# A change to a kernel

A Trainium2 kernel in raw Bass. Each change is traced through the code before it is run; then its result is given, and at the end why.

## The inputs

From the reference program:

~~~python
kernel_name = 'mk_dlrm_tower_d1_rec_r8_0af57e'
~~~

The reference program's inputs, by name, type and shape:

~~~text
r_bottom_mlp_out: float32 [2048, 128]
ids: int32 [2048, 27]
tbl_0: float32 [1000, 128]
tbl_1: float32 [12500, 128]
tbl_2: float32 [1250, 128]
tbl_3: float32 [125000, 128]
tbl_4: float32 [1000, 128]
tbl_5: float32 [12500, 128]
tbl_6: float32 [1250, 128]
tbl_7: float32 [1250, 128]
tbl_8: float32 [1000, 128]
tbl_9: float32 [12500, 128]
tbl_10: float32 [12500, 128]
tbl_11: float32 [12500, 128]
tbl_12: float32 [1000, 128]
tbl_13: float32 [1250, 128]
tbl_14: float32 [1000, 128]
tbl_15: float32 [1000, 128]
tbl_16: float32 [12500, 128]
tbl_17: float32 [12500, 128]
tbl_18: float32 [1250, 128]
tbl_19: float32 [12500, 128]
tbl_20: float32 [1250, 128]
tbl_21: float32 [1250, 128]
tbl_22: float32 [1250, 128]
tbl_23: float32 [1000, 128]
tbl_24: float32 [1250, 128]
tbl_25: float32 [1250, 128]
tbl_26: float32 [1000, 128]
W_top1: float32 [607, 512]
b_top1: float32 [512]
W_top2: float32 [512, 256]
b_top2: float32 [256]
W_top3: float32 [256, 1]
~~~

## The kernel

This version passes the check below.

~~~python
import concourse.bass as bass
from concourse import mybir
from contextlib import ExitStack
B = 2048
F = 27
D = 128
VOCAB = [1000, 12500, 1250, 125000, 1000, 12500, 1250, 1250, 1000, 12500, 12500, 12500, 1000, 1250,
         1000, 1000, 12500, 12500, 1250, 12500, 1250, 1250, 1250, 1000, 1250, 1250, 1000]
N1, N2 = 512, 256
PAIRS = F * (F - 1) // 2
ROWS = 125
SMALLEST = [f for f in range(F) if VOCAB[f] == 8 * ROWS]
NEXT = [f for f in range(F) if VOCAB[f] == 10 * ROWS]
HOT_TABLES = SMALLEST[:4] + NEXT[:1] + SMALLEST[4:6] + NEXT[1:2] + SMALLEST[6:]
HOT = len(HOT_TABLES)
GATHERED_TABLES = [f for f in range(F) if f not in HOT_TABLES]
GATHERED = len(GATHERED_TABLES)
ORDER = HOT_TABLES + GATHERED_TABLES
CHUNKS = [VOCAB[f] // ROWS for f in HOT_TABLES]
HALF = 128
HALVES = B // HALF
TILE = 2 * HALF
WINDOW = 4
WIDE = WINDOW * HALF
OWN = [[(0, 1)], [(2, 3), (4,)], [(5, 6), (7,)], [(8, 9)]]
PARTS = 2
MASKS = 5
SLOTS = 2
STAGES = 3
PAD = 32
PACK = 2
GRAM_ROWS = (PACK - 1) * PAD + F - 1
COLUMNS = 64
STRIPS = 128 // COLUMNS
STRIP = 16
SET = STRIPS * STRIP
SETS = HALF // SET
X_CHUNKS = 3
WEIGHT_LOADS = 6 + X_CHUNKS
SPLIT = 112
Y_COLUMNS = 32
Y_STRIPS = 128 // Y_COLUMNS
def spread(count, most):
    n = -(-count // most)
    sizes = [count // n + (i < count % n) for i in range(n)]
    return [(sum(sizes[:i]), size) for i, size in enumerate(sizes)]
GROUPS = spread(GATHERED, 4)
NG = len(GROUPS)
RING = 2 * NG
BLOCKS = [(F - X_CHUNKS - 3 * r, F - 1 - 3 * r) for r in range(-(-(F - 1) // X_CHUNKS))]
BLOCK_ROW = [sum(n for _, n in BLOCKS[:r]) for r in range(len(BLOCKS))]
X_ROWS = [sum(n for i, n in BLOCKS if i + c > 0) for c in range(X_CHUNKS)]
assert max(X_ROWS) <= 128
LAST = HALVES - 1
TILES = HALVES // 2
UNITS = TILES + 1
BANKS = 3
def used(n, b):
    return (n - b + BANKS - 1) // BANKS
LOOKUPS = [(ks, 0, m + 1) for m in range(WINDOW) for ks in OWN[m] if len(ks) == 2]
FRONT = len(LOOKUPS)
AFTER = []
for h in range(LAST):
    AFTER.append([len(LOOKUPS) + i for i in range(len(OWN[h % WINDOW]))])
    LOOKUPS += [(ks, h + 1, min(WINDOW, LAST - h)) for ks in OWN[h % WINDOW]]
ENTRIES = [CHUNKS[ks[0]] * len(ks) // 2 for ks, _, _ in LOOKUPS]
def entries_to(n):
    return sum(ENTRIES[:n])
def owner(entry):
    return max(n for n in range(len(LOOKUPS)) if entries_to(n) <= entry)
def lookup_fills(n):
    return [("lookup", n, k) for k in LOOKUPS[n][0]]
LATE = {ks[0]: m for m in range(WINDOW) for ks in OWN[m] if len(ks) == 1}
SPLITS = [k for k in range(HOT) if k not in LATE] + list(LATE)
EXTRA = [[k for k, m in LATE.items() if h <= m] for h in range(max(LATE.values()) + 1)]
EXTRA_IDS = [(h, k) for h, ks in enumerate(EXTRA) for k in ks]
def groups_of(h):
    return range(NG + (h < len(EXTRA)))
FRONT_ORDER = [("lookup", 0), ("lookup", 1), ("transpose", 0, 0), ("transpose", 0, 1), ("lookup", 2),
               ("transpose", 0, 2), ("transpose", 0, 3), ("transpose", 0, 4), ("transpose", 0, 5), ("lookup", 3)]
assert FRONT == 4 and NG == 5
FILLS = []
for what in FRONT_ORDER:
    FILLS += lookup_fills(what[1]) if what[0] == "lookup" else [what]
FRONT_FILLS = len(FILLS)
for h in range(HALVES):
    if h > 0:
        FILLS += [("transpose", h, g) for g in groups_of(h)]
    if h < LAST:
        for n in AFTER[h]:
            FILLS += lookup_fills(n)
NUMBER = {what: n for n, what in enumerate(FILLS)}
def transpose_fill(h, g):
    return NUMBER["transpose", h, g]
def lookup_fill(n, k):
    return NUMBER["lookup", n, k]
def on_scalar(fill):
    return fill < FRONT_FILLS or fill % 2 == 1
def unit_columns(u):
    if u < TILES - 1:
        return u % 2, 0, TILE
    return (TILES - 1) % 2, (u - TILES + 1) * HALF, HALF
def build(nc, tables, idx_d, hot_ids_d, bottom_d, w1_d, wa_d, wb_d, b1_d, w2_d, b2_d, w3_d, ident_d, rowid_d, out_d):
    fp32, i32 = mybir.dt.float32, mybir.dt.int32
    f32r = mybir.dt.float32r
    ALU = mybir.AluOpType
    ACT = mybir.ActivationFunctionType
    ctx = ExitStack()
    with ctx:
        def sb(name, shape, dt):
            return ctx.enter_context(nc.sbuf_tensor(name, shape, dt))
        def ps(name, shape):
            return ctx.enter_context(nc.psum_tensor(name, shape, fp32))
        def sem(name):
            return ctx.enter_context(nc.semaphore(name))
        idx = sb("idx", [128, HALVES * GATHERED + len(EXTRA_IDS)], i32)
        rows = sb("rows", [128, 2, GATHERED * D], fp32)
        eT = sb("eT", [128, HALF, PAD], fp32)
        eH = sb("eH", [128, HOT, WIDE], fp32)
        pairs = sb("pairs", [128, (F - 1) * HALF], fp32)
        x = sb("x", [128, 2, 2, X_CHUNKS * HALF], fp32)
        bottom = sb("bottom", [128, 2, TILE], fp32)
        parts = [sb(f"parts{k}", [128, PARTS, CHUNKS[k] * D], f32r) for k in range(HOT)]
        mask = sb("mask", [128, MASKS, 2 * WIDE], f32r)
        hot_i = sb("hot_i", [128, SLOTS, 2 * WIDE], i32)
        rowid = sb("rowid", [128, 8 + 10], fp32)
        ident = sb("ident", [128, 128], fp32)
        w1 = sb("w1", [128, X_CHUNKS + 1, N1], fp32)
        w2 = sb("w2", [128, N1 // 128, N2], fp32)
        w3 = sb("w3", [128, N2 // 128, Y_COLUMNS], fp32)
        b1 = sb("b1", [128, N1 // 128], fp32)
        b2 = sb("b2", [128, N2 // 128], fp32)
        h1 = sb("h1", [128, N1 // 128, TILE], fp32)
        wb = h1[:, 0:N1 // TILE, :].rearrange("p m s -> p (m s)")
        h2 = sb("h2", [128, N2 // 128, TILE], fp32)
        y = sb("y", [128, TILE // Y_STRIPS], fp32)
        col_bank = [ps(f"col_bank{b}", [128, 512]) for b in range(BANKS)]
        gram_bank = [ps(f"gram_bank{b}", [128, STRIP // PACK, 32 * PACK]) for b in range(BANKS)]
        mlp_bank = [ps(f"mlp_bank{b}", [128, 2, TILE]) for b in range(2)]
        extra_gathered = [sem(f"extra_gathered{h}") for h in range(len(EXTRA))]
        idx_loaded = sem("idx_loaded")
        gathered = [sem(f"gathered{s}") for s in range(RING)]
        rowid_loaded = sem("rowid_loaded")
        ident_loaded = sem("ident_loaded")
        weights_loaded = sem("weights_loaded")
        w1_summed = sem("w1_summed")
        pads_cleared = sem("pads_cleared")
        table_loaded = [sem(f"table_loaded{s}") for s in range(STAGES)]
        high_made = sem("high_made")
        low_made = sem("low_made")
        hot_ids_loaded = [sem(f"hot_ids_loaded{s}") for s in range(SLOTS)]
        masks_made = sem("masks_made")
        masks_used = sem("masks_used")
        col_full = [sem(f"col_full{b}") for b in range(BANKS)]
        col_copied = [sem(f"col_copied{b}") for b in range(BANKS)]
        hot_copied = sem("hot_copied")
        gram_full = [sem(f"gram_full{b}") for b in range(BANKS)]
        gram_copied = [sem(f"gram_copied{b}") for b in range(BANKS)]
        x_loaded = [sem(f"x_loaded{p}") for p in range(2)]
        last_x_loaded = sem("last_x_loaded")
        bottom_loaded = [sem(f"bottom_loaded{p}") for p in range(2)]
        l1_full = sem("l1_full")
        h1_made = sem("h1_made")
        l2_full = sem("l2_full")
        h2_made = sem("h2_made")
        l3_full = sem("l3_full")
        y_made = sem("y_made")
        y_stored = sem("y_stored")
        def rows_of(h, g):
            first, size = GROUPS[g]
            return rows[:, h % 2, first * D:(first + size) * D]
        def stage_of(k):
            at = SPLITS.index(k) % STAGES * 8 * D
            return pairs[:, at:at + CHUNKS[k] * D]
        def extra_row(h, k):
            at = (h % 2 * len(LATE) + list(LATE).index(k)) * D
            return h1[:, 2:4, :].rearrange("p m s -> p (m s)")[:, at:at + D]
        def row_of(k, c):
            at = c if CHUNKS[k] == 8 else 8 + c
            return rowid[0:ROWS, at:at + 1]
        def gathered_count(h, g):
            n = h * NG + g
            return 16 * sum(GROUPS[k % NG][1] for k in range(n % RING, n + 1, RING))
        def transposed(h, g):
            n = transpose_fill(h, g)
            if g == NG:
                ks = EXTRA[h]
                step = ks[1] - ks[0] if len(ks) == 2 else 1
                return eT[:, :, ks[0]:ks[-1] + 1:step], \
                    col_bank[n % BANKS][:, 0:len(ks) * HALF].rearrange("p (f s) -> p s f", s=HALF)
            return eT[:, :, HOT + GROUPS[g][0]:HOT + GROUPS[g][0] + GROUPS[g][1]], \
                col_bank[n % BANKS][:, 0:GROUPS[g][1] * HALF].rearrange("p (f s) -> p s f", s=HALF)
        def looked_up(n, k):
            _, _, wide = LOOKUPS[n]
            first = (WINDOW - wide) * HALF if n < FRONT else 0
            return eH[:, k, first:first + wide * HALF], col_bank[lookup_fill(n, k) % BANKS][:, 0:wide * HALF]
        def pairs_of(s, t, j):
            a = s * SET + t * STRIP
            return pairs[0:F - 1, :].rearrange("p (g s) -> p g s", s=HALF)[:, :, a + j:a + STRIP:PACK]
        def gram_of(b, t, j):
            row = COLUMNS * t + PAD * j
            return gram_bank[b][row:row + F - 1, :, j * (F - 1):(j + 1) * (F - 1)].rearrange("p q g -> p g q")
        def x_block(h, r):
            (i, n), row = BLOCKS[r], BLOCK_ROW[r]
            c = max(0, 1 - i)
            return x[row:row + n, h // 2 % 2, h % 2, c * HALF:X_CHUNKS * HALF], \
                pairs[0:n, (i + c - 1) * HALF:(i + X_CHUNKS - 1) * HALF]
        def layer1_out(u, m):
            if u == TILES:
                return (*col_bank, gram_bank[1].rearrange("p q g -> p (q g)"))[m][:, 0:HALF]
            _, at, size = unit_columns(u)
            return mlp_bank[m // 2][:, m % 2, at:at + size]
        def layer2_out(u, m):
            if u == TILES:
                return gram_bank[2].rearrange("p q g -> p (q g)")[:, m * HALF:(m + 1) * HALF]
            _, at, size = unit_columns(u)
            return mlp_bank[0][:, m, at:at + size]
        def layer3_out(u):
            _, _, size = unit_columns(u)
            if u == TILES:
                return gram_bank[0].rearrange("p q g -> p (q g)")[:, 0:size // Y_STRIPS]
            return mlp_bank[1][:, 0, 0:size // Y_STRIPS]
        block = ctx.enter_context(nc.Block())
        @block.gpsimd
        def _(pool):
            pool.wait_ge(idx_loaded, 16)
            for h in range(HALVES):
                for g, (first, size) in enumerate(GROUPS):
                    before = h * NG + g - RING
                    if before >= 0:
                        n = transpose_fill(before // NG, before % NG)
                        pool.wait_ge(col_full[n % BANKS], n // BANKS + 1)
                    if h >= 2 and g == 0:
                        last = (h - 1) * SETS - 1
                        pool.wait_ge(gram_full[last % BANKS], last // BANKS + 1)
                    for i in range(size):
                        f = first + i
                        pool.indirect_dma_start(
                            out=rows_of(h, g)[:, i * D:(i + 1) * D], out_offset=None, in_=tables[GATHERED_TABLES[f]],
                            in_offset=bass.IndirectOffsetOnAxis(ap=idx[:, h * GATHERED + f:h * GATHERED + f + 1], axis=0),
                        ).then_inc(gathered[(h * NG + g) % RING], 16)
                if h < len(EXTRA):
                    if h >= 2:
                        n = transpose_fill(h - 2, NG)
                        pool.wait_ge(col_full[n % BANKS], n // BANKS + 1)
                    for k in EXTRA[h]:
                        at = HALVES * GATHERED + EXTRA_IDS.index((h, k))
                        pool.indirect_dma_start(
                            out=extra_row(h, k), out_offset=None, in_=tables[HOT_TABLES[k]],
                            in_offset=bass.IndirectOffsetOnAxis(ap=idx[:, at:at + 1], axis=0),
                        ).then_inc(extra_gathered[h], 16)
            for b in range(BANKS):
                pool.wait_ge(gram_copied[b], STRIPS * used(HALVES * SETS, b))
            for r in range(2, len(BLOCKS), 3):
                out, src = x_block(LAST, r)
                pool.dma_start(out, src).then_inc(last_x_loaded, 16)
        @block.sync
        def _(sp):
            def load_table(k):
                src = tables[HOT_TABLES[k]].rearrange("(p c) d -> p (c d)", c=CHUNKS[k])
                for a, b in ((0, SPLIT), (SPLIT, ROWS)):
                    sp.dma_start(stage_of(k)[a:b, :], src[a:b, :]).then_inc(table_loaded[SPLITS.index(k) % STAGES], 16)
            def load_hot_ids(n):
                ks, _, wide = LOOKUPS[n]
                size = len(ks) * wide * HALF
                if n >= SLOTS:
                    sp.wait_ge(masks_made, entries_to(n - SLOTS + 1))
                src = hot_ids_d[n:n + 1, 0:size]
                sp.dma_start(hot_i[:, n % SLOTS, 0:size], src.broadcast_to([128, size])).then_inc(hot_ids_loaded[n % SLOTS], 16)
            def load_bottom(t):
                if t >= 2:
                    sp.wait_ge(l1_full, 2 * (t - 1))
                sp.dma_start(bottom[:, t % 2, :], bottom_d[:, t * TILE:(t + 1) * TILE]).then_inc(bottom_loaded[t % 2], 16)
            def load_x(h, blocks):
                for b in range(BANKS):
                    sp.wait_ge(gram_copied[b], STRIPS * used((h + 1) * SETS, b))
                for r in blocks:
                    out, src = x_block(h, r)
                    sp.dma_start(out, src).then_inc(x_loaded[h % 2], 16)
            def store_y(t):
                sp.wait_ge(y_made, UNITS if t == TILES - 1 else t + 1)
                parts_of_y = 2 if t == TILES - 1 else 1
                out = out_d[:, t * TILE:(t + 1) * TILE].rearrange("a (h c s) -> c (a h) s", h=parts_of_y, c=Y_STRIPS)
                src = y[0:128:Y_COLUMNS, :].rearrange("c (h s) -> c h s", h=parts_of_y)
                sp.dma_start(out, src).then_inc(y_stored, 16)
            sp.dma_start(idx[:, :], idx_d).then_inc(idx_loaded, 16)
            load_table(SPLITS[0])
            load_hot_ids(0)
            sp.dma_start(rowid[:, :], rowid_d).then_inc(rowid_loaded, 16)
            load_table(SPLITS[1])
            load_table(SPLITS[2])
            load_hot_ids(1)
            sp.dma_start(ident[:, :], ident_d).then_inc(ident_loaded, 16)
            for i in range(STAGES, HOT):
                sp.wait_ge(low_made, i - 1 if i == HOT - 1 else i - STAGES + 1)
                load_table(SPLITS[i])
                if i in (4, 6):
                    load_hot_ids(i // 2)
            load_hot_ids(FRONT)
            sp.dma_start(w1[:, X_CHUNKS, :], wa_d).then_inc(weights_loaded, 16)
            sp.dma_start(wb, wb_d).then_inc(weights_loaded, 16)
            for c in range(X_CHUNKS):
                sp.dma_start(w1[0:X_ROWS[c], c, :], w1_d[0:X_ROWS[c], c * N1:(c + 1) * N1]).then_inc(weights_loaded, 16)
            sp.dma_start(w2[:, :, :], w2_d.rearrange("(c p) n -> p c n", p=128)).then_inc(weights_loaded, 16)
            sp.dma_start(w3[:, :, :].rearrange("p c m -> p (c m)"), w3_d).then_inc(weights_loaded, 16)
            sp.dma_start(b1[:, :], b1_d).then_inc(weights_loaded, 16)
            sp.dma_start(b2[:, :], b2_d).then_inc(weights_loaded, 16)
            for n in range(FRONT + 1, AFTER[1][0] + 1):
                load_hot_ids(n)
            for h in range(HALVES):
                if h % 2 == 0:
                    load_bottom(h // 2)
                    if h >= 4:
                        store_y(h // 2 - 2)
                load_x(h, range(0, len(BLOCKS), 3) if h == LAST else range(len(BLOCKS)))
                if h + 1 < LAST:
                    for n in AFTER[h + 1][1:] + (AFTER[h + 2][:1] if h + 2 < LAST else []):
                        load_hot_ids(n)
            store_y(TILES - 2)
            store_y(TILES - 1)
            sp.wait_ge(y_stored, 16 * TILES)
        @block.scalar
        def _(act):
            def make_high(k):
                i = SPLITS.index(k)
                act.wait_ge(table_loaded[i % STAGES], 32 * (i // STAGES) + 32)
                nc.scalar.activation(parts[k][0:ROWS, 0, :], stage_of(k)[0:ROWS, :], ACT.Copy).then_inc(high_made, 1)
            def copy_lookup(n):
                for k in LOOKUPS[n][0]:
                    fill = lookup_fill(n, k)
                    if on_scalar(fill):
                        act.wait_ge(col_full[fill % BANKS], fill // BANKS + 1)
                        out, src = looked_up(n, k)
                        nc.scalar.activation(out, src, ACT.Copy).then_inc(col_copied[fill % BANKS], 1)
            def copy_transposed(h, g):
                fill = transpose_fill(h, g)
                if on_scalar(fill):
                    act.wait_ge(col_full[fill % BANKS], fill // BANKS + 1)
                    out, src = transposed(h, g)
                    nc.scalar.activation(out, src, ACT.Copy).then_inc(col_copied[fill % BANKS], 1)
            def place_hot(h, m):
                ks = [k for k in sum(OWN[m], ()) if h >= len(EXTRA) or k not in EXTRA[h]]
                at, first, last = (h - m - 1) % WINDOW * HALF, ks[0], ks[-1] + 1
                return nc.scalar.activation(eT[:, :, first:last].rearrange("p s f -> p f s"),
                                            eH[:, first:last, at:at + HALF], ACT.Copy)
            def place_early(h):
                for b in range(BANKS):
                    act.wait_ge(gram_full[b], used(h * SETS, b))
                for m in range(WINDOW):
                    if m != (h - 1) % WINDOW:
                        place_hot(h, m)
            def place_late(h):
                for n in AFTER[h - 1]:
                    for k in LOOKUPS[n][0]:
                        fill = lookup_fill(n, k)
                        act.wait_ge(col_copied[fill % BANKS], fill // BANKS + 1)
                place_hot(h, (h - 1) % WINDOW).then_inc(hot_copied, 1)
            def copy_pairs(h):
                if h > 0:
                    act.wait_ge(x_loaded[(h - 1) % 2], 16 * len(BLOCKS) * ((h - 1) // 2 + 1))
                else:
                    act.wait_ge(low_made, HOT)
                for s in range(SETS):
                    n = h * SETS + s
                    act.wait_ge(gram_full[n % BANKS], n // BANKS + 1)
                    for j in range(PACK):
                        last = nc.scalar.activation(pairs_of(s, 1, j), gram_of(n % BANKS, 1, j), ACT.Copy)
                    last.then_inc(gram_copied[n % BANKS], 1)
            def relu1(u, b):
                _, at, size = unit_columns(u)
                act.wait_ge(l1_full, 2 * u + b + 1)
                if u == 0 and b == 0:
                    act.wait_ge(w1_summed, 1)
                for m in range(2 * b, 2 * b + 2):
                    last = nc.scalar.activation(h1[:, m, at:at + size], layer1_out(u, m), ACT.Relu, bias=b1[:, m:m + 1])
                last.then_inc(h1_made, 1)
            def relu2(u):
                _, at, size = unit_columns(u)
                act.wait_ge(l2_full, u + 1)
                for m in range(2):
                    last = nc.scalar.activation(h2[:, m, at:at + size], layer2_out(u, m), ACT.Relu, bias=b2[:, m:m + 1])
                last.then_inc(h2_made, 1)
            def copy_y(u):
                _, at, size = unit_columns(u)
                act.wait_ge(l3_full, u + 1)
                if u > 0:
                    act.wait_ge(y_stored, 16 * min(u, TILES - 1))
                nc.scalar.activation(y[:, at // Y_STRIPS:(at + size) // Y_STRIPS], layer3_out(u), ACT.Copy).then_inc(y_made, 1)
            for k in SPLITS[0:3]:
                make_high(k)
            copy_lookup(0)
            for k in SPLITS[3:6]:
                make_high(k)
            copy_lookup(1)
            copy_transposed(0, 0)
            copy_transposed(0, 1)
            for k in SPLITS[6:8]:
                make_high(k)
            copy_lookup(2)
            for g in (2, 3, 4, 5):
                copy_transposed(0, g)
            for k in LATE:
                make_high(k)
            for m in range(WINDOW):
                for n in [n for n in range(FRONT) if LOOKUPS[n][0] in OWN[m]]:
                    if n == FRONT - 1:
                        copy_lookup(n)
                    for k in LOOKUPS[n][0]:
                        fill = lookup_fill(n, k)
                        act.wait_ge(col_copied[fill % BANKS], fill // BANKS + 1)
                last = place_hot(0, m)
            last.then_inc(hot_copied, 1)
            copy_pairs(0)
            place_early(1)
            for n in AFTER[0]:
                copy_lookup(n)
            place_late(1)
            for h in range(1, HALVES):
                for g in groups_of(h):
                    copy_transposed(h, g)
                if h % 2 == 0 and h >= 4:
                    copy_y(h // 2 - 2)
                copy_pairs(h)
                if h % 2 == 0:
                    relu1(h // 2 - 1, 0)
                elif h >= 3:
                    relu2(h // 2 - 1)
                if h < LAST:
                    place_early(h + 1)
                    for n in AFTER[h]:
                        copy_lookup(n)
                    place_late(h + 1)
                if h % 2 == 0:
                    relu1(h // 2 - 1, 1)
            for b in range(BANKS):
                act.wait_ge(gram_copied[b], STRIPS * used(HALVES * SETS, b))
            for r in range(1, len(BLOCKS), 3):
                out, src = x_block(LAST, r)
                nc.scalar.dma_start(out, src).then_inc(x_loaded[LAST % 2], 16)
            copy_y(TILES - 2)
            relu1(TILES - 1, 0)
            relu1(TILES - 1, 1)
            relu2(TILES - 1)
            for m in range(N1 // 128):
                act.wait_ge(l1_full, 2 * TILES + m + 1)
                nc.scalar.activation(h1[:, m, HALF:TILE], layer1_out(TILES, m), ACT.Relu, bias=b1[:, m:m + 1])\
                    .then_inc(h1_made, 1)
            relu2(TILES)
            for u in range(TILES - 1, UNITS):
                copy_y(u)
        @block.vector
        def _(dve):
            nc.vector.memset(eT[:, :, F:PAD], 0.0).then_inc(pads_cleared, 1)
            def make_masks(n, part=slice(None)):
                ks, _, wide = LOOKUPS[n]
                size = wide * HALF
                dve.wait_ge(hot_ids_loaded[n % SLOTS], 16 * (n // SLOTS) + 16)
                for c in range(ENTRIES[n])[part]:
                    entry = entries_to(n) + c
                    if entry >= MASKS:
                        old = owner(entry - MASKS)
                        at = entry - MASKS - entries_to(old)
                        if at < ENTRIES[old] - 1:
                            dve.wait_ge(masks_used, entries_to(old) - old + at + 1)
                        else:
                            fill = lookup_fill(old, LOOKUPS[old][0][-1])
                            dve.wait_ge(col_full[fill % BANKS], fill // BANKS + 1)
                    ids = hot_i[0:ROWS, n % SLOTS, 0:len(ks) * size]
                    if len(ks) == 2:
                        last = nc.vector.tensor_scalar(mask[0:ROWS, entry % MASKS, 0:2 * size], ids, row_of(ks[0], c), None,
                                                       ALU.is_equal)
                    else:
                        for i in range(2):
                            last = nc.vector.tensor_scalar(mask[0:ROWS, entry % MASKS, i * size:(i + 1) * size], ids,
                                                           row_of(ks[0], 2 * c + i), None, ALU.is_equal)
                    last.then_inc(masks_made, 1)
                    dve.drain()
            def copy_lookup(n):
                for k in LOOKUPS[n][0]:
                    fill = lookup_fill(n, k)
                    if not on_scalar(fill):
                        dve.wait_ge(col_full[fill % BANKS], fill // BANKS + 1)
                        dve.wait_ge(hot_copied, LOOKUPS[n][1])
                        out, src = looked_up(n, k)
                        nc.vector.tensor_copy(out, src).then_inc(col_copied[fill % BANKS], 1)
            def copy_transposed(h, g):
                fill = transpose_fill(h, g)
                if not on_scalar(fill):
                    dve.wait_ge(col_full[fill % BANKS], fill // BANKS + 1)
                    out, src = transposed(h, g)
                    nc.vector.tensor_copy(out, src).then_inc(col_copied[fill % BANKS], 1)
            def copy_pairs(h):
                if h > 0:
                    dve.wait_ge(x_loaded[(h - 1) % 2], 16 * len(BLOCKS) * ((h - 1) // 2 + 1))
                for s in range(SETS):
                    n = h * SETS + s
                    dve.wait_ge(gram_full[n % BANKS], n // BANKS + 1)
                    for j in range(PACK):
                        last = nc.vector.tensor_copy(pairs_of(s, 0, j), gram_of(n % BANKS, 0, j))
                    last.then_inc(gram_copied[n % BANKS], 1)
            dve.wait_ge(rowid_loaded, 16)
            def make_low(k):
                dve.wait_ge(high_made, SPLITS.index(k) + 1)
                nc.vector.tensor_tensor(parts[k][0:ROWS, 1, :], stage_of(k)[0:ROWS, :],
                                        parts[k][0:ROWS, 0, :].bitcast(fp32), ALU.subtract).then_inc(low_made, 1)
            for n in range(FRONT):
                for k in LOOKUPS[n][0]:
                    make_low(k)
                make_masks(n)
            def make_entries(first, end):
                for n in range(FRONT, len(LOOKUPS)):
                    a, b = max(first, entries_to(n)), min(end, entries_to(n + 1))
                    if a < b:
                        make_masks(n, slice(a - entries_to(n), b - entries_to(n)))
            def masks_behind_gram(h):
                n = AFTER[h][0]
                pair_used = entries_to(n + 1) + MASKS
                make_entries(entries_to(n) + MASKS, pair_used)
                copy_lookup(n)
                for single in AFTER[h][1:]:
                    make_entries(pair_used, entries_to(single + 1) + MASKS)
                    copy_lookup(single)
            for k in LATE:
                make_low(k)
            ahead = entries_to(FRONT) + MASKS
            make_entries(entries_to(FRONT), ahead - 2)
            copy_pairs(0)
            make_entries(ahead - 2, ahead)
            masks_behind_gram(0)
            dve.wait_ge(weights_loaded, 16 * WEIGHT_LOADS)
            nc.vector.tensor_tensor(w1[:, X_CHUNKS, :], w1[:, X_CHUNKS, :], wb, ALU.add).then_inc(w1_summed, 1)
            for h in range(1, HALVES):
                for g in groups_of(h):
                    copy_transposed(h, g)
                copy_pairs(h)
                if h < LAST:
                    masks_behind_gram(h)
        @block.tensor
        def _(pe):
            def fill_free(fill):
                if fill >= BANKS:
                    pe.wait_ge(col_copied[fill % BANKS], fill // BANKS)
            def look_up(n):
                ks, _, wide = LOOKUPS[n]
                size, chunks = wide * HALF, CHUNKS[ks[0]]
                for k in ks:
                    fill_free(lookup_fill(n, k))
                    if n < FRONT or k in LATE and n == AFTER[LATE[k]][1]:
                        pe.wait_ge(low_made, SPLITS.index(k) + 1)
                for c in range(chunks):
                    entry = entries_to(n) + c * len(ks) // 2
                    if len(ks) == 2 or c % 2 == 0:
                        pe.wait_ge(masks_made, entry + 1)
                    for i, k in enumerate(ks):
                        fill = lookup_fill(n, k)
                        at = (i if len(ks) == 2 else c % 2) * size
                        for part in range(PARTS):
                            last = nc.tensor.matmul(
                                col_bank[fill % BANKS][:, 0:size], parts[k][0:ROWS, part, c * D:(c + 1) * D],
                                mask[0:ROWS, entry % MASKS, at:at + size], start=(c == 0 and part == 0),
                                stop=(c == chunks - 1 and part == PARTS - 1))
                        if c == chunks - 1:
                            last.then_inc(col_full[fill % BANKS], 1)
                    if c < chunks - 1 and (len(ks) == 2 or c % 2 == 1):
                        last.then_inc(masks_used, 1)
            def transpose(h, g):
                fill = transpose_fill(h, g)
                if g == NG:
                    pe.wait_ge(extra_gathered[h], 16 * len(EXTRA[h]))
                    sources = [extra_row(h, k) for k in EXTRA[h]]
                else:
                    pe.wait_ge(gathered[(h * NG + g) % RING], gathered_count(h, g))
                    sources = [rows_of(h, g)[:, i * D:(i + 1) * D] for i in range(GROUPS[g][1])]
                fill_free(fill)
                for i, src in enumerate(sources):
                    last = nc.tensor.transpose(col_bank[fill % BANKS][:, i * HALF:(i + 1) * HALF], src, ident[:, :])
                last.then_inc(col_full[fill % BANKS], 1)
            def multiply_pairs(h):
                for g in groups_of(h)[-3:]:
                    fill = transpose_fill(h, g)
                    pe.wait_ge(col_copied[fill % BANKS], fill // BANKS + 1)
                pe.wait_ge(hot_copied, h + 1)
                for s in range(SETS):
                    n = h * SETS + s
                    if n >= BANKS:
                        pe.wait_ge(gram_copied[n % BANKS], STRIPS * (n // BANKS))
                    for q in range(STRIP // PACK):
                        for t in range(STRIPS):
                            a = s * SET + t * STRIP + q * PACK
                            last = nc.tensor.matmul(
                                gram_bank[n % BANKS][COLUMNS * t:COLUMNS * t + GRAM_ROWS, q, 0:PACK * (F - 1)],
                                eT[:, a:a + PACK, :].rearrange("p s f -> p (s f)")[:, 0:GRAM_ROWS],
                                eT[:, a:a + PACK, 1:F], start=True, stop=True)
                    last.then_inc(gram_full[n % BANKS], 1)
            def layer1(u, blocks):
                buf, at, size = unit_columns(u)
                for m in blocks:
                    if m == 0:
                        for half in ((0, 1) if u < TILES - 1 else (0,)):
                            pe.wait_ge(x_loaded[half], 16 * len(BLOCKS) * (u + 1))
                        pe.wait_ge(bottom_loaded[buf], 16 * (u // 2 + 1))
                        if u > 0:
                            pe.wait_ge(h2_made, u)
                    if m == 2 and u > 0:
                        pe.wait_ge(y_made, u)
                    nc.tensor.matmul(layer1_out(u, m), w1[:, X_CHUNKS, m * 128:(m + 1) * 128], bottom[:, buf, at:at + size],
                                     start=True, stop=False)
                    for c in range(X_CHUNKS):
                        k = X_ROWS[c]
                        last = nc.tensor.matmul(layer1_out(u, m).rearrange("p (h s) -> p h s", s=HALF),
                                                w1[0:k, c, m * 128:(m + 1) * 128],
                                                x[0:k, buf, at // HALF:(at + size) // HALF, c * HALF:(c + 1) * HALF],
                                                start=False, stop=(c == X_CHUNKS - 1))
                    if m % 2 == 1:
                        last.then_inc(l1_full, 1)
            def last_layer1_bottom():
                pe.wait_ge(gram_copied[1], STRIPS * used(HALVES * SETS, 1))
                for m in range(N1 // 128):
                    nc.tensor.matmul(layer1_out(TILES, m), w1[:, X_CHUNKS, m * 128:(m + 1) * 128],
                                     bottom[:, (TILES - 1) % 2, HALF:TILE], start=True, stop=False)
            def last_layer1_pairs():
                direct = sum(1 for r in range(len(BLOCKS)) if r % 3 != 2)
                pe.wait_ge(x_loaded[LAST % 2], 16 * (len(BLOCKS) * (TILES - 1) + direct))
                pe.wait_ge(last_x_loaded, 16 * (len(BLOCKS) - direct))
                for m in range(N1 // 128):
                    for c in range(X_CHUNKS):
                        k = X_ROWS[c]
                        last = nc.tensor.matmul(layer1_out(TILES, m), w1[0:k, c, m * 128:(m + 1) * 128],
                                                x[0:k, (TILES - 1) % 2, 1, c * HALF:(c + 1) * HALF],
                                                start=False, stop=(c == X_CHUNKS - 1))
                    last.then_inc(l1_full, 1)
            def layer2(u):
                _, at, size = unit_columns(u)
                pe.wait_ge(h1_made, 2 * u + (2 if u < TILES else 4))
                for m in range(N2 // 128):
                    for c in range(N1 // 128):
                        last = nc.tensor.matmul(layer2_out(u, m), w2[:, c, m * 128:(m + 1) * 128],
                                                h1[:, c, at:at + size], start=(c == 0), stop=(c == N1 // 128 - 1))
                last.then_inc(l2_full, 1)
            def layer3(u):
                _, at, size = unit_columns(u)
                pe.wait_ge(h2_made, u + 1)
                part = size // Y_STRIPS
                for c in range(N2 // 128):
                    for t in range(Y_STRIPS):
                        last = nc.tensor.matmul(layer3_out(u)[t * Y_COLUMNS:(t + 1) * Y_COLUMNS, :], w3[:, c, :],
                                                h2[:, c, at + t * part:at + (t + 1) * part],
                                                start=(c == 0), stop=(c == N2 // 128 - 1))
                last.then_inc(l3_full, 1)
            for what, *which in FRONT_ORDER:
                if what == "lookup":
                    look_up(*which)
                else:
                    if which[1] == 0:
                        pe.wait_ge(ident_loaded, 16)
                    transpose(*which)
            pe.wait_ge(pads_cleared, 1)
            multiply_pairs(0)
            for n in AFTER[0]:
                look_up(n)
            for h in range(1, LAST):
                for g in groups_of(h):
                    transpose(h, g)
                if h % 2 == 0:
                    if h >= 4:
                        layer3(h // 2 - 2)
                    if h == 2:
                        pe.wait_ge(weights_loaded, 16 * WEIGHT_LOADS)
                        pe.wait_ge(w1_summed, 1)
                    layer1(h // 2 - 1, range(2))
                elif h >= 3:
                    layer2(h // 2 - 1)
                multiply_pairs(h)
                for n in AFTER[h]:
                    look_up(n)
                if h % 2 == 0:
                    layer1(h // 2 - 1, range(2, 4))
            for g in range(NG):
                transpose(LAST, g)
            layer2(TILES - 2)
            multiply_pairs(LAST)
            layer3(TILES - 2)
            layer1(TILES - 1, range(4))
            last_layer1_bottom()
            layer2(TILES - 1)
            last_layer1_pairs()
            layer2(TILES)
            layer3(TILES - 1)
            layer3(TILES)
def kernel(**inputs):
    import numpy as np
    import concourse.bacc as bacc
    from concourse.bass_utils import run_bass_kernel_spmd
    nc = bacc.Bacc("TRN2", target_bir_lowering=False, num_devices=1)
    arrays = {}
    def put(name, a):
        a = np.ascontiguousarray(a)
        arrays[name] = a
        return nc.dram_tensor(name, a.shape, mybir.dt.from_np(a.dtype), kind="ExternalInput").ap()
    ids = np.asarray(inputs["ids"])
    w_top1 = np.asarray(inputs["W_top1"])
    w1_pairs = np.zeros((max(X_ROWS), X_CHUNKS, N1), w_top1.dtype)
    for (first, n), row in zip(BLOCKS, BLOCK_ROW):
        for i in range(max(first, 1), first + X_CHUNKS):
            for j in range(i):
                a, b = max(ORDER[i], ORDER[j]), min(ORDER[i], ORDER[j])
                w1_pairs[row + j, i - first] = w_top1[D + a * (a - 1) // 2 + b]
    hot_ids = np.zeros((len(LOOKUPS), 2 * WIDE), ids.dtype)
    for n, (ks, first, wide) in enumerate(LOOKUPS):
        part = ids[first * HALF:(first + wide) * HALF, [HOT_TABLES[k] for k in ks]]
        hot_ids[n, 0:part.size] = part.T.reshape(-1)
    w_top3 = np.asarray(inputs["W_top3"])
    w3_padded = np.zeros((128, N2 // 128, Y_COLUMNS), w_top3.dtype)
    w3_padded[:, :, 0] = w_top3.reshape(N2 // 128, 128).T
    gather_ids = ids[:, GATHERED_TABLES].reshape(HALVES, HALF, GATHERED).transpose(1, 0, 2)
    extra_ids = [ids[h * HALF:(h + 1) * HALF, [HOT_TABLES[k]]] for h, k in EXTRA_IDS]
    row_ids = [np.arange(128 * c, dtype=np.float32).reshape(128, c) for c in (8, 10)]
    tables = [put(f"in_tbl_{f}", inputs[f"tbl_{f}"]) for f in range(F)]
    args = [
        put("in_gather_ids", np.concatenate([gather_ids.reshape(HALF, -1)] + extra_ids, axis=1)),
        put("in_hot_ids", hot_ids),
        put("in_bottom", np.asarray(inputs["r_bottom_mlp_out"]).T),
        put("in_w1_pairs", w1_pairs.reshape(-1, X_CHUNKS * N1)),
        put("in_w1_bottom_a", w_top1[0:D]),
        put("in_w1_bottom_b", w_top1[D + PAIRS:]),
        put("in_b1", np.asarray(inputs["b_top1"]).reshape(N1 // 128, 128).T),
        put("in_w2", inputs["W_top2"]),
        put("in_b2", np.asarray(inputs["b_top2"]).reshape(N2 // 128, 128).T),
        put("in_w3", w3_padded.reshape(128, -1)),
        put("in_identity", np.eye(128, dtype=np.float32)),
        put("in_row_of_chunk", np.concatenate(row_ids, axis=1)),
    ]
    out = nc.dram_tensor("out_y", (1, B), mybir.dt.float32, kind="ExternalOutput").ap()
    build(nc, tables, *args, out)
    r = run_bass_kernel_spmd(nc, [arrays], core_ids=[0])
    return r.results[0]["out_y"].reshape(B, 1)
~~~

## The check

Each version is built for the chip and then run in the instruction-level simulator with its race detector on. The run must end, and the outputs must be finite and agree with the reference within bounds. A version can fail by a data race, a semaphore race, a deadlock, NaN or inf, wrong values, a read of memory that it has not written, or a refusal by the build. The simulator fills memory that was never written with NaN and refuses most reads of bytes that still belong to an earlier tile.

## Change 1, to the kernel above

~~~diff
--- before.py
+++ after.py
@@ -217,8 +217,9 @@
             return mlp_bank[0][:, m, at:at + size]
         def layer3_out(u):
             _, _, size = unit_columns(u)
-            if u == TILES:
-                return gram_bank[0].rearrange("p q g -> p (q g)")[:, 0:size // Y_STRIPS]
+            if u in (TILES - 2, TILES):
+                first = 0 if u < TILES else TILE // Y_STRIPS
+                return gram_bank[0].rearrange("p q g -> p (q g)")[:, first:first + size // Y_STRIPS]
             return mlp_bank[1][:, 0, 0:size // Y_STRIPS]
         block = ctx.enter_context(nc.Block())
         @block.gpsimd
@@ -310,14 +311,14 @@
             for h in range(HALVES):
                 if h % 2 == 0:
                     load_bottom(h // 2)
-                    if h >= 4:
-                        store_y(h // 2 - 2)
+                    if h >= 6:
+                        store_y(h // 2 - 3)
                 load_x(h, range(0, len(BLOCKS), 3) if h == LAST else range(len(BLOCKS)))
                 if h + 1 < LAST:
                     for n in AFTER[h + 1][1:] + (AFTER[h + 2][:1] if h + 2 < LAST else []):
                         load_hot_ids(n)
-            store_y(TILES - 2)
-            store_y(TILES - 1)
+            for t in range(TILES - 3, TILES):
+                store_y(t)
             sp.wait_ge(y_stored, 16 * TILES)
         @block.scalar
         def _(act):
@@ -368,7 +369,7 @@
                     last.then_inc(gram_copied[n % BANKS], 1)
             def relu1(u, b):
                 _, at, size = unit_columns(u)
-                act.wait_ge(l1_full, 2 * u + b + 1)
+                act.wait_ge(l1_full, 2 * u + (1 if b == 1 else 2))
                 if u == 0 and b == 0:
                     act.wait_ge(w1_summed, 1)
                 for m in range(2 * b, 2 * b + 2):
@@ -419,12 +420,12 @@
                 for g in groups_of(h):
                     copy_transposed(h, g)
                 if h % 2 == 0 and h >= 4:
-                    copy_y(h // 2 - 2)
+                    relu2(h // 2 - 2)
+                elif h >= 3:
+                    if h >= 5:
+                        copy_y(h // 2 - 2)
+                    relu1(h // 2 - 1, 0)
                 copy_pairs(h)
-                if h % 2 == 0:
-                    relu1(h // 2 - 1, 0)
-                elif h >= 3:
-                    relu2(h // 2 - 1)
                 if h < LAST:
                     place_early(h + 1)
                     for n in AFTER[h]:
@@ -437,9 +438,10 @@
             for r in range(1, len(BLOCKS), 3):
                 out, src = x_block(LAST, r)
                 nc.scalar.dma_start(out, src).then_inc(x_loaded[LAST % 2], 16)
+            relu2(TILES - 2)
+            relu1(TILES - 1, 1)
+            relu1(TILES - 1, 0)
             copy_y(TILES - 2)
-            relu1(TILES - 1, 0)
-            relu1(TILES - 1, 1)
             relu2(TILES - 1)
             for m in range(N1 // 128):
                 act.wait_ge(l1_full, 2 * TILES + m + 1)
@@ -595,14 +597,14 @@
             def layer1(u, blocks):
                 buf, at, size = unit_columns(u)
                 for m in blocks:
-                    if m == 0:
+                    if m == 2:
                         for half in ((0, 1) if u < TILES - 1 else (0,)):
                             pe.wait_ge(x_loaded[half], 16 * len(BLOCKS) * (u + 1))
                         pe.wait_ge(bottom_loaded[buf], 16 * (u // 2 + 1))
-                        if u > 0:
-                            pe.wait_ge(h2_made, u)
-                    if m == 2 and u > 0:
-                        pe.wait_ge(y_made, u)
+                        if u > 1:
+                            pe.wait_ge(y_made, u - 1)
+                    if m == 0 and u > 0:
+                        pe.wait_ge(h2_made, u)
                     nc.tensor.matmul(layer1_out(u, m), w1[:, X_CHUNKS, m * 128:(m + 1) * 128], bottom[:, buf, at:at + size],
                                      start=True, stop=False)
                     for c in range(X_CHUNKS):
@@ -615,6 +617,7 @@
                         last.then_inc(l1_full, 1)
             def last_layer1_bottom():
                 pe.wait_ge(gram_copied[1], STRIPS * used(HALVES * SETS, 1))
+                pe.wait_ge(bottom_loaded[(TILES - 1) % 2], 16 * ((TILES - 1) // 2 + 1))
                 for m in range(N1 // 128):
                     nc.tensor.matmul(layer1_out(TILES, m), w1[:, X_CHUNKS, m * 128:(m + 1) * 128],
                                      bottom[:, (TILES - 1) % 2, HALF:TILE], start=True, stop=False)
@@ -640,6 +643,10 @@
             def layer3(u):
                 _, at, size = unit_columns(u)
                 pe.wait_ge(h2_made, u + 1)
+                if u < TILES - 2:
+                    pe.wait_ge(h1_made, 2 * (u + 1) + 1)
+                elif u == TILES - 2:
+                    pe.wait_ge(gram_copied[0], STRIPS * used(HALVES * SETS, 0))
                 part = size // Y_STRIPS
                 for c in range(N2 // 128):
                     for t in range(Y_STRIPS):
@@ -662,26 +669,30 @@
                 for g in groups_of(h):
                     transpose(h, g)
                 if h % 2 == 0:
-                    if h >= 4:
-                        layer3(h // 2 - 2)
                     if h == 2:
                         pe.wait_ge(weights_loaded, 16 * WEIGHT_LOADS)
                         pe.wait_ge(w1_summed, 1)
-                    layer1(h // 2 - 1, range(2))
+                    layer1(h // 2 - 1, (2,))
                 elif h >= 3:
-                    layer2(h // 2 - 1)
+                    if h >= 5:
+                        layer3(h // 2 - 2)
+                    layer1(h // 2 - 1, (1,))
                 multiply_pairs(h)
                 for n in AFTER[h]:
                     look_up(n)
                 if h % 2 == 0:
-                    layer1(h // 2 - 1, range(2, 4))
+                    layer1(h // 2 - 1, (3, 0))
+                elif h >= 3:
+                    layer2(h // 2 - 1)
             for g in range(NG):
                 transpose(LAST, g)
+            layer3(TILES - 3)
+            layer1(TILES - 2, (1,))
+            multiply_pairs(LAST)
             layer2(TILES - 2)
-            multiply_pairs(LAST)
+            last_layer1_bottom()
+            layer1(TILES - 1, (2, 3, 0, 1))
             layer3(TILES - 2)
-            layer1(TILES - 1, range(4))
-            last_layer1_bottom()
             layer2(TILES - 1)
             last_layer1_pairs()
             layer2(TILES)
~~~

### Trace

1. The hunks in order.
- `layer3_out`: u=6 moves from `mlp_bank[1]` to `gram_bank[0]` columns 0:64; u=8 moves to columns 64:96.
- sync: `store_y` runs one tile later (h>=6, tile h//2-3); the tail stores tiles 5, 6, 7.
- `relu1`: waits `l1_full` 2u+1 for b=1 and 2u+2 for b=0.
- scalar loop: even h>=4 runs `relu2(h//2-2)`; odd h runs `copy_y(h//2-2)` from h=5 and `relu1(h//2-1, 0)`; the tail is reordered.
- `layer1`: input and `y_made` waits sit at m==2, and `h2_made` at m==0; the y wait becomes u-1.
- `last_layer1_bottom`: adds a `bottom_loaded` wait.
- `layer3`: adds an `h1_made` or `gram_copied[0]` wait.
- tensor loop and tail: layer 1 is split as m=2 / (3,0) / 1; layer2, layer3 and `last_layer1_bottom` move.

2. Constants: HALVES=16, TILES=8, LAST=15, UNITS=9, SETS=4. `used(64,0)`=22, `used(64,1)`=21 and `used(64,2)`=21. Tile u runs m=2 early in h=2u+2, then 3 and 0 at its end, and m=1 in h=2u+3 before `multiply_pairs`. `l1_full` rises at m=3 (to 2u+1) and at m=1 (to 2u+2). So b=1 (m 2,3) waits for the first count and b=0 (m 0,1) for the second. The swapped values match the new order.

3. Does `bottom` or `x` get overwritten early, now that m=1 runs an h later? `load_bottom(t)` waits `l1_full` 2(t-1), the m=1 increment of tile t-2. For t=2 that is 2, from PE h=3; for t=7 it is 12, from PE h=13. `load_x` for tile t follows it on the sync queue, so buffer t%2 is free. The scalar DMA of half 15 follows `relu1(5,0)`, which waited for 12; the pool DMA waits for all `gram_copied`, which follow PE's `multiply_pairs(15)`. All are ordered.

4. `mlp_bank[1]`: can `layer3(u)` overwrite m=2,3 of tile u+1 before they are read? `pe.wait_ge(h1_made, 2 * (u + 1) + 1)`: at u=0 the value is 3, which is `relu1(1,1)`, at the end of scalar h=4; at u=5 it is 13, `relu1(6,1)` at the end of h=14. Both precede PE's `layer3` at h=5 and in the tail without needing anything from it. Bank and bytes are free, and no cycle forms.

5. Next write to that bank: `layer1(u, 2)` waits `y_made` u-1. At u=2, h=6, the value is 1: `copy_y(0)` at scalar h=5. At u=7 it is 6: `copy_y(5)` at scalar h=15. At u=1 no y exists; tile 0's m=2,3 were read before `layer2(0)` passed `h1_made` 2. While `relu1(u,1)` reads this bank, PE's m=0 goes to `mlp_bank[0]`. The Trainium skill's PSUM page forbids a TensorE write beside another engine's access in one bank and quadrant; these orders avoid it.

6. `mlp_bank[0]`: `layer1(u, 0)` waits `h2_made` u, which is `relu2(u-1)`'s read of layer 2. At u=1 that is scalar h=4, after `layer2(0)` closes PE h=3. At u=7 it is 7, `relu2(6)` in the tail. m=1 follows m=0 on PE, and `layer2(u)` waits `h1_made` 2u+2, after both ReLUs. Starting m=1 clears has_written bits but not m=0's data, and m=0's group is already finished.

7. SBUF `h1`: `relu1(u,1)` now comes before `relu1(u,0)`. Could it overwrite what `layer2(u-1)` reads? PE issues `layer2(u-1)` at the end of h=2u+1 and m=3 of tile u in h=2u+2; matmuls complete in order by the skill's TensorE page, so `l1_full` 2u+1 covers it. For u=0, `h1[:,0:2]` is `wb` and is guarded by `w1_summed` in b=0. The b=1 half holds `extra_row`; its last reader is `transpose(2,5)`, earlier on PE than m=2 of tile 0. `b1` is loaded because PE took `weights_loaded` first.

8. SBUF `h2`: `relu2(u)` waits `l2_full` u+1. `layer3(u-1)` is on PE in h=2u+3, before `layer2(u)` at the end of that h. In the tail `layer3(5)` precedes `layer2(6)`, and `layer3(6)` precedes `layer2(7)`. `relu2(8)` writes 128:256 while `layer3(7)` reads 0:128. There is no overlap.

9. `y`: `copy_y(1)` at scalar h=7 waits `y_stored` 16, from `store_y(0)` at sync h=6, which waits `y_made` 1 from scalar h=5. Middle trip: `copy_y(3)` at h=11 needs 48; `store_y(2)` is at sync h=10. Last: `copy_y(5)` at h=15 needs 80; `store_y(4)` is at sync h=14. `copy_y(6)` needs 96, `store_y(5)` after `load_x(15)`. `copy_y(7)` and `copy_y(8)` need 112; `store_y(7)` waits 9. Every tile is stored once and only one store is in flight, so 16-step waits cannot be met by mixed increments.

10. Tail walk for a deadlock. PE: `layer3(5)` needs `h2_made` 6 (scalar h=14) and `h1_made` 13. m=1 of tile 6 raises `l1_full` to 14. Scalar h=15 does `copy_y(5)`, `relu1(6,0)`, then `copy_pairs(15)`, so `multiply_pairs(15)` advances. `layer2(6)` needs `h1_made` 14. `last_layer1_bottom` needs `gram_copied[1]` 42 and `bottom_loaded[1]` 64: tiles 1, 3, 5, 7 give four loads. `layer1(7)` raises 15 then 16, after `relu2(6)` gives `h2_made` 7. Scalar takes `relu1(7,1)`, `relu1(7,0)`, then `copy_y(6)` needs `l3_full` 7; `layer3(6)` needs 7 and `gram_copied[0]` 44. `layer2(7)` needs 16, already given. Last pairs give 17..20, and `layer2(8)` needs `h1_made` 20, which is 16+4. All counts agree.

11. Reused gram and column banks. `layer3(6)` enters `gram_bank[0]` only after both engines' copies. `layer3(8)` enters it after `h2_made` 9, which follows `copy_y(6)` on the in-order scalar queue; its columns 64:96 are disjoint from 0:64. Does a `start=True` there harm a pending group? The open unit-8 groups are in the three column banks and `gram_bank[1]`; nothing else writes these between bottom and pairs. Column banks were drained by the three `col_copied` waits in `multiply_pairs(15)`, covering all three banks. `gram_bank[2]` is used by `layer2(8)` after scalar has waited for all copies. `layer3(7)` uses `mlp_bank[1]` after `h1_made` 16.

12. `x_loaded` waits moved from m=0 to m=2, the first block run, so the other blocks inherit them. The same-parity increment two halves later starts only after `copy_pairs` consumed the earlier load, so no ambiguous wait appears. For tile 7 only half 0 is needed, as read.

13. No fault was found. The riskiest access is `layer3(u)` writing over tile u+1's m=2,3 in `mlp_bank[1]`; `pe.wait_ge(h1_made, 2 * (u + 1) + 1)` closes it. The forecast is a pass.

Verdict before the run: it passes the check (chance of passing: 92 in 100).

### Result

The version passed the check. It also gave the right result on a Trainium2 chip.

## Why change 1 passed

A near version failed with a data race:

~~~text
RaceCondition: Single-core race (core 0)
READ(bottom) without proper synchronization with prior op WRITE(bottom) that updates bottom_loaded1 to 64, but this READ only waited on bottom_loaded1 >= 48. The prior op is SDMA packets on HWDGE queue of SP (qSPDynamicHW) engines 0,1,2,3,4,5,6,7,8,9,10,11,12,13,14,15 (#196 on engine 0).
Prior Instruction I-1257 :  SP DMACopy wait:S[l1_full]>=12 out=[dt.float32@bottom_set+256:[[512, 128], [1, 256]]] in=[dt.float32@in_bottom_set+1792:[[2048, 128], [1, 256]]] queue=qSPDynamicHW mode=Copy oob_is_err=True cce_op=AluOpType.bypass single_packet=False ant_dge_precooked=True  update:S[bottom_loaded1]+=16
[cut]
~~~

From that version to this one:

~~~diff
--- before.py
+++ after.py
@@ -218,6 +218,6 @@
         def layer3_out(u):
             _, _, size = unit_columns(u)
-            if u >= TILES - 2:
-                first = {TILES - 2: 0, TILES - 1: TILE // Y_STRIPS, TILES: (TILE + HALF) // Y_STRIPS}[u]
+            if u in (TILES - 2, TILES):
+                first = 0 if u < TILES else TILE // Y_STRIPS
                 return gram_bank[0].rearrange("p q g -> p (q g)")[:, first:first + size // Y_STRIPS]
             return mlp_bank[1][:, 0, 0:size // Y_STRIPS]
@@ -422,9 +422,9 @@
                 if h % 2 == 0 and h >= 4:
                     relu2(h // 2 - 2)
-                elif h % 2 == 1 and h >= 3:
+                elif h >= 3:
+                    if h >= 5:
+                        copy_y(h // 2 - 2)
                     relu1(h // 2 - 1, 0)
                 copy_pairs(h)
-                if h % 2 == 1 and h >= 5:
-                    copy_y(h // 2 - 2)
                 if h < LAST:
                     place_early(h + 1)
@@ -618,4 +618,5 @@
             def last_layer1_bottom():
                 pe.wait_ge(gram_copied[1], STRIPS * used(HALVES * SETS, 1))
+                pe.wait_ge(bottom_loaded[(TILES - 1) % 2], 16 * ((TILES - 1) // 2 + 1))
                 for m in range(N1 // 128):
                     nc.tensor.matmul(layer1_out(TILES, m), w1[:, X_CHUNKS, m * 128:(m + 1) * 128],
~~~

The moved call could most easily have broken the tail. In the old kernel `layer1(TILES - 1, range(4))` ran before `last_layer1_bottom()`, so its wait for `bottom_loaded[1]` at 64 also covered the helper's read of `bottom[:, 1, HALF:TILE]`. The change runs the helper first. On PE the newest earlier wait on that semaphore is then tile 5's, 16*(5//2+1) = 48, while tile 7's load raises it to 64. `multiply_pairs(LAST)` and `gram_copied[1]` at 42 do not prove that DMA complete.

The near version's message names this read: PE "only waited on bottom_loaded1 >= 48", and the write is the SP DMA of `in_bottom_set+1792`, columns 7*256 onward, which waits `l1_full` 12. The added line `pe.wait_ge(bottom_loaded[(TILES - 1) % 2], 16 * ((TILES - 1) // 2 + 1))` asks for 64. The rule is in the message: a read that nothing else orders after the producing DMA must wait for the value that this DMA raises. The Trainium skill's DMA page agrees that only the full increment means the data has landed.

The other moved accesses are ordered in the code. For u up to 5 `layer3(u)` waits `h1_made` 2u+3 before it overwrites `mlp_bank[1]`, `layer3(6)` waits `gram_copied[0]` at 44, and `layer3(7)` follows the wait of `layer2(7)` for `h1_made` 16. No run without these waits is shown here.

The trace in hindsight. The forecast was right. Step 10 holds the deciding count, `bottom_loaded[1]` 64 from four loads, but uses it only against deadlock and never asks what orders the helper's read once it precedes `layer1(7)`. Step 13 ranks the `mlp_bank[1]` overwrite as the riskiest access, which step 4 closes correctly.

One statement in step 10 is false: "raises 15 then 16, after `relu2(6)` gives `h2_made` 7". The order is (2, 3, 0, 1) and the `h2_made` wait sits at m=0, so 15 comes after m=3 without it; only 16 needs it. The no-deadlock finding stands, and the passing run confirms it. No step rested on left-out lines.

To carry over. When a call moves ahead of another on the same engine, list the semaphore values that the other call had waited for on its behalf, and check that each buffer it reads is still covered up to the last DMA's value.
